# A change to a kernel

A Trainium2 kernel in raw Bass. Each change is traced through the code before it is run; then its result is given, and at the end why.

## The inputs

From the reference program:

~~~python
kernel_name = 'mk_xattn_ffn_d2_seqx_r4_9f5bfe'
~~~

The reference program's inputs, by name, type and shape:

~~~text
x: float32 [8, 256, 512]
ctx_2048: float32 [8, 256, 512]
mask_SxS2_bc0: bool [256, 256]
mask_BxS2_bk0: bool [8, 256]
L0_xattn_Wq: float32 [512, 512]
L0_xattn_bq: float32 [512]
L0_xattn_Wk: float32 [128, 512]
L0_xattn_bk: float32 [128]
L0_xattn_Wv: float32 [128, 512]
L0_xattn_bv: float32 [128]
L0_xattn_Wo: float32 [512, 512]
L0_xattn_bo: float32 [512]
L0_ffn_w1: float32 [1365, 512]
L0_ffn_w3: float32 [1365, 512]
L0_ffn_w2: float32 [512, 1365]
L1_ffn_router_w: float32 [32, 512]
L1_ffn_gate_w: float32 [32, 192, 512]
L1_ffn_up_w: float32 [32, 192, 512]
L1_ffn_down_w: float32 [32, 512, 192]
~~~

## The kernel

This version passes the check below. Parts that the changes do not touch are left out, as marked.

~~~python
from contextlib import ExitStack
import numpy as np
import concourse.bass as bass
from concourse import mybir
F32 = mybir.dt.float32
F16 = mybir.dt.float16
I32 = mybir.dt.int32
U32 = mybir.dt.uint32
U8 = mybir.dt.uint8
ALU = mybir.AluOpType
ACT = mybir.ActivationFunctionType
AX = mybir.AxisListType
P = 128
BATCH, SEQ, DM = 8, 256, 512
TOKENS = BATCH * SEQ
TT = SEQ // P
FT = DM // P
HEADS, GROUPS, HD = 32, 8, 16
HPG = HEADS // GROUPS
KVW = GROUPS * HD
HIDDEN = int(2 * DM * 4 / 3)
HT = -(-HIDDEN // P)
HPAD = HT * P
HPAIRS = -(-HT // 2)
EXPERTS, INTER, TOPK = 32, 192, 4
TILES = TOKENS // P
BS = 256
NBLK = TOKENS * TOPK // BS + EXPERTS - 1
SLOTS = NBLK * BS
EPS = 1e-5
MASKED = -60000.0
ZERO_RUN = 504
ZERO_RUNS = SLOTS * 2 * DM // (P * BATCH * ZERO_RUN)
ROW_PAD = 4 * HD
ROW_MAX = ROW_PAD + 1
ROWS_A = ROW_MAX
ROWS_B = ROW_MAX + 3
G_SCALE = 1.0 / 64.0
P_SCALE = 256.0
HI, LO = 0, 1
PASSES = ((HI, HI), (HI, LO), (LO, HI))
def pair_width(hp):
    return min(2, HT - 2 * hp) * SEQ
def pick(view, n):
    if isinstance(n, int):
        return view[n]
    names = " ".join("bcde"[:len(view.shape) - 2])
    return view[bass.ds(n, 1)].rearrange(f"o a {names} -> (o a) {names}")
def early(n):
    return isinstance(n, int) and n < 2
# ... lines 51 to 66 left out
def build(nc, x_d, ctx_d, ctxT_d, mq_d, mk_d, pad_d, wq_d, bq_d, wk_d, bk_d, wv_d, bv_d, wo_d, bo_d,
          w1_d, w3_d, w2_d, rw_d, gu_d, da_d, db_d, out_d):
    def dram(name, shape, dt):
        return nc.dram_tensor(name, shape, dt, kind="Internal").ap()
# ... lines 71 to 80 left out
    with ctx:
        def sb(name, shape, dt, scope=ctx):
            return scope.enter_context(nc.sbuf_tensor(name, shape, dt))
        def sem(name):
            return ctx.enter_context(nc.semaphore(name))
        bank = ctx.enter_context(nc.psum_tensor("bank", [P, 8, 512], F32))
# ... lines 87 to 99 left out
def dense_layers(nc, dense, sb, sem, bank, ident, ident16, ones16, route_w, route_e,
# ... lines 101 to 103 left out
    def t(name, shape, dt, scope=dense):
        return sb(name, shape, dt, scope)
    wq16 = t("wq16", [P, 2, FT, DM], F16)
    wk16 = t("wk16", [P, 2, FT, KVW], F16)
# ... lines 108 to 116 left out
    bk_col = t("bk_col", [KVW, 1], F32)
# ... lines 118 to 130 left out
    xnf = t("xnf", [P, TT, DM], F32)
    xTf16 = t("xTf16", [P, 2, FT, SEQ], F16)
    ctxT_raw = t("ctxT_raw", [P, FT, SEQ], F32)
    ctxT16 = t("ctxT16", [P, 2, FT, SEQ], F16)
    q16 = t("q16", [P, 2, FT, SEQ], F16)
    k16 = t("k16", [KVW, 2, SEQ], F16)
# ... lines 137 to 145 left out
    v_ones = t("v_ones", [P, TT, GROUPS, 32], F32)
# ... lines 147 to 150 left out
    xn = t("xn", [P, TT, DM], F32)
# ... lines 152 to 157 left out
    nothing = t("nothing", [1, 3], F32)
    eps_col = t("eps_col", [P, TT], F32)
    probs = t("probs", [P, 8, 1024], F32)
# ... lines 161 to 176 left out
    lg_neg = t("lg_neg", [P, TT], F32)
    lg_exp = t("lg_exp", [P, TT, EXPERTS], F32)
# ... lines 179 to 194 left out
    S_SCALE = float(np.float32(1.0) / np.sqrt(np.float32(DM)))
    LN2, LN3, LN4 = range(3)
    T_ATTN_OUT, T_FFN, T_ROUTER = range(3)
    UNITS_B, UNITS_A = 16, 32
    A_IN_FFN = {2: (2, 2), 3: (2, 2), 4: (3, 3), 5: (3, 3)}
    A_BEFORE_DOWN, A_AFTER_DOWN, A_AFTER_S = range(20, 24), range(24, 28), range(28, 32)
    DVE_FRONT_STEPS, DVE_BACK_STEPS, POOL_BACK_STEPS = 5, 28, 3
    def a_in_ffn(hp, place):
        first = sum(sum(n) for h, n in A_IN_FFN.items() if h < hp)
        here = A_IN_FFN.get(hp, (0, 0))
        first += here[0] * place
        return range(first, first + here[place])
    class Chain:
        def __init__(self, eng, sem_, per, b):
            self.eng, self.sem, self.per, self.b, self.n = eng, sem_, per, b, 0
        def then(self, ins, alone=False):
            self.n += 1
            ins.then_inc(self.sem, 1)
            if alone:
                wait_apart(self.eng, self.sem, self.b * self.per + self.n)
            else:
                self.eng.wait_ge(self.sem, self.b * self.per + self.n)
        def end(self):
            assert self.n == self.per, self.n
    def wait_apart(dve, semaphore, value):
        dve.wait_ge(semaphore, value)
        dve.memset(nothing[:, 0:1], 0.0)
    def all_steps(eng, front, step):
        front(0)
        with eng.Fori(0, BATCH - 1) as b:
            step(b, True)
        step(BATCH - 1, False)
    block = dense.enter_context(nc.Block())
    @block.sync
    def _(sp):
        def sp_wait(semaphore, value):
            value = sp.snap(value)
            sp.wait_ge(s["ones_set"], 5)
            sp.wait_ge(semaphore, value)
        def rows(dram, b):
            return pick(dram.rearrange("(b t p) c -> b p t c", b=BATCH, p=P), b)
        def load_x(b):
            sp.dma_start(xin[:], pick(x_d, b).rearrange("(t p) d -> p t d", p=P)).then_inc(s["x_loaded"], 16)
        def load_ctx(b):
            sp.dma_start(ctx_raw[:], pick(ctx_d, b).rearrange("(t p) d -> p t d", p=P)).then_inc(s["ctx_loaded"], 16)
        def load_ctxT(b):
            sp.dma_start(ctxT_raw[:], pick(ctxT_d, b).rearrange("(t p) k -> p t k", p=P)
                         ).then_inc(s["ctxT_loaded"], 16)
        def stack_keys_queries(c):
            sp.wait_ge(s["k_split"], c + 1)
            for part in (HI, LO):
                sp.dma_start(k_dram[part], k16[:, part, :]).then_inc(s["k_stored"], 16)
            sp.wait_ge(s["k_stored"], c * 32 + 32)
            for i, part in enumerate((HI, LO, HI, LO)):
# ... lines 249 to 254 left out
            for part in (HI, LO):
                sp.dma_start(q_dram[part].rearrange("(t p) q -> p t q", p=P),
                             q16[:, part]).then_inc(s["q_stored"], 16)
            sp.wait_ge(s["q_stored"], c * 32 + 32)
            for i, part in enumerate((HI, HI, LO, LO)):
                sp.dma_start(q_stack[i * HD:(i + 1) * HD],
                             q_dram[part].rearrange("(h d) q -> d h q", d=HD)).then_inc(s["q_stacked"], 16)
        def stack_maxima(c):
            sp.wait_ge(s["m_split"], c + 1)
            sp.dma_start(m_dram.rearrange("i h q -> h i q"), m16[:]).then_inc(s["m_stored"], 16)
            sp.wait_ge(s["m_stored"], c * 16 + 16)
            for tt in range(TT):
                sp.dma_start(q_stack[ROW_MAX:ROW_MAX + 3, :, tt * P:(tt + 1) * P],
                             m_dram[:, tt * HEADS:(tt + 1) * HEADS, :]).then_inc(s["m_stacked"], 16)
        def front(c):
            stack_keys_queries(c)
            sp.wait_ge(s["ctxT_lo"], c + 1)
            load_ctxT(c + 1)
            sp.wait_ge(s["biased"], c + 1)
            sp.wait_ge(s["xf_ready"], 2 * c + 2)
            load_x(c + 1)
            stack_maxima(c)
# ... lines 277 to 311 left out
    def _(pool):
        def context_low(c):
            pool.wait_ge(s["ctxT_hi"], c + 1)
            pool.tensor_tensor(ctxT16[:, LO], ctxT_raw[:], ctxT16[:, HI], ALU.subtract).then_inc(s["ctxT_lo"], 1)
        def front_deviation(c):
            pool.wait_ge(s["f_stats"], c + 1)
            pool.tensor_tensor(var_epsf[:], momentsf[:, :, 1], eps_col[:], ALU.add).then_inc(s["poolf_step"], 1)
            pool.wait_ge(s["poolf_step"], c + 1)
            pool.tensor_tensor(rstdf[:], var_epsf[:], neg_half[:], ALU.pow).then_inc(s["f_rstd"], 1)
        def add_bias(c):
            pool.tensor_tensor(xres[:], xin[:], bo_row[:].unsqueeze(1).to_broadcast([P, TT, DM]),
                               ALU.add).then_inc(s["biased"], 1)
        def front(c):
            context_low(c)
            front_deviation(c)
            add_bias(c)
        def step(b, front_too):
            steps = Chain(pool, s["pool_step"], POOL_BACK_STEPS, b)
            def inverse_deviation(ln):
                pool.wait_ge(s["stats_ready"], b * 3 + ln + 1)
                steps.then(pool.tensor_tensor(var_eps[:], moments[:, :, 1], eps_col[:], ALU.add))
                pool.tensor_tensor(rstd[:], var_eps[:], neg_half[:], ALU.pow).then_inc(s["rstd_ready"], 1)
# ... lines 334 to 336 left out
            pool.wait_ge(s["ctx_hi"], b + 1)
            pool.tensor_tensor(ctx16[:, LO], ctx_raw[:], ctx16[:, HI], ALU.subtract).then_inc(s["ctx_lo"], 1)
            inverse_deviation(LN2)
            if front_too:
# ... lines 341 to 363 left out
    @block.scalar
    def _(act):
        def front_high(c):
            for i in range(2):
                act.wait_ge(s["f_transposed"], c * 2 + i + 1)
                act.copy(xTf16[:, HI, 2 * i:2 * i + 2, :].rearrange("p t n -> p (t n)"),
                         bank[:, 7 - i, :]).then_inc(s["f_hi"], 1)
        def queries_high(c, hts):
            for ht in hts:
                act.wait_ge(s["q_ready"], c * FT + ht // 2 * 2 + 2)
                act.activation(q16[:, HI, ht], bank[:, 7 - ht // 2, (ht % 2) * SEQ:(ht % 2 + 1) * SEQ],
                               ACT.Identity, bias=bq_col[:, ht:ht + 1]).then_inc(s["q_hi"], 1)
        def front(c):
            front_high(c)
            queries_high(c, range(FT))
        def step(b, front_too):
            def high_part(which, first_bank):
                for i in range(2):
                    act.wait_ge(s["transposed"], b * 6 + 2 * which + i + 1)
                    act.copy(xT16[:, HI, 2 * i:2 * i + 2, :].rearrange("p t n -> p (t n)"),
                             bank[:, first_bank + i, :]).then_inc(s["hi_ready"], 1)
            for u in range(UNITS_B):
                if u >= 8:
                    act.wait_ge(s["pv_done"], b * 4 + (u - 8) // 4 + 1)
                act.wait_ge(s["b_ready"], b * UNITS_B + u + 1)
                act.activation(probs[:, u % 8], bank[:, 2 * (u % 2):2 * (u % 2) + 2, :].rearrange("p a n -> p (a n)"),
                               ACT.Exp, scale=1.0 / 4.0).then_inc(s["exp_done"], 1)
                if u in (10, UNITS_B - 1):
                    gg = 0 if u == 10 else 1
                    act.wait_ge(s["pv_done"], b * 4 + 2 * gg + 2)
                    act.copy(attn_raw[:, gg].rearrange("p r n -> p (r n)"),
                             bank[:, 4:6, :].rearrange("p a n -> p (a n)")).then_inc(s["raw_kept"], 1)
            if front_too:
                front_high(b + 1)
            high_part(T_ATTN_OUT, 4)
            if front_too:
                queries_high(b + 1, range(FT))
            high_part(T_FFN, 2)
            for hp in range(HPAIRS + 1):
                if hp < HPAIRS:
                    w = pair_width(hp)
# ... lines 405 to 415 left out
            def rows_high(ln):
                for tt in range(TT):
                    act.wait_ge(s["xn_ready"], b * 6 + 2 * ln + tt + 1)
                    act.copy(xs16[:, tt, HI], xn[:, tt]).then_inc(s["rows_hi"], 1)
            act.wait_ge(s["xn_stored"], b * 16 + 16)
            rows_high(LN3)
# ... lines 422 to 426 left out
                act.wait_ge(s["p_ready"], b * FT + et + 1)
                act.copy(p16[:, HI, et], p32[:, et]).then_inc(s["p_hi"], 1)
            rows_high(LN4)
            high_part(T_ROUTER, 0)
            act.wait_ge(s["lmax_ready"], b + 1)
            for tt in range(TT):
                act.activation(lg_exp[:, tt], bank[:, 4, tt * EXPERTS:(tt + 1) * EXPERTS], ACT.Exp,
                               bias=lg_neg[:, tt:tt + 1],
                               accum_out=lg_sum[:, tt:tt + 1]).then_inc(s["lexp_ready"], 1)
        all_steps(act, front, step)
    @block.tensor
    def _(pe):
        def three(out, left, right, n):
            for i in range(n):
                for j, (lp, rp) in enumerate(PASSES):
                    last = pe.matmul(out, left(lp, i), right(rp, i), start=(i == 0 and j == 0),
                                     stop=(i == n - 1 and j == 2))
            return last
        def turn(src, banks, signal, before=()):
            for ft in range(FT):
                if ft == 2:
                    for semaphore, value in before:
                        pe.wait_ge(semaphore, value)
                for tt in range(TT):
                    last = pe.transpose(
                        bank[:, banks[ft // 2], (ft % 2) * SEQ + tt * P:(ft % 2) * SEQ + (tt + 1) * P],
                        src[:, tt, ft * P:(ft + 1) * P], ident[:])
                if ft % 2 == 1:
                    last.then_inc(s[signal], 1)
        def keys_values(c):
            pe.wait_ge(s["ctxT_hi"], c + 1)
            pe.wait_ge(s["ctxT_lo"], c + 1)
            three(bank[0:KVW, 6, 0:SEQ], lambda p, i: wk16[:, p, i, :], lambda p, i: ctxT16[:, p, i, :],
                  FT)
            for kt in range(TT):
                last = three(bank[:, 6, SEQ + kt * KVW:SEQ + (kt + 1) * KVW],
                             lambda p, i: ctxT16[:, p, i, kt * P:(kt + 1) * P],
                             lambda p, i: wv16[:, p, i, :], FT)
            last.then_inc(s["v_ready"], 1)
        def turn_front(c):
            pe.wait_ge(s["xf_ready"], c * 2 + 2)
            turn(xnf, (7, 6), "f_transposed", before=((s["k_split"], c + 1), (s["v_placed"], c + 1)))
        def queries(c, hts):
            pe.wait_ge(s["f_lo"], c * 2 + 2)
            for ht in hts:
                three(bank[:, 7 - ht // 2, (ht % 2) * SEQ:(ht % 2 + 1) * SEQ],
                      lambda p, i: wq16[:, p, i, ht * P:(ht + 1) * P],
                      lambda p, i: xTf16[:, p, i, :], FT).then_inc(s["q_ready"], 1)
        def stacked(c):
            pe.wait_ge(s["k_stacked"], c * 80 + 80)
            pe.wait_ge(s["q_stacked"], c * 64 + 64)
        def scores_a(c, units):
            for u in units:
# ... lines 480 to 485 left out
                for r in range(2):
                    h = HPG * g + 2 * half + r
                    last = pe.matmul(out[:, r * SEQ:(r + 1) * SEQ],
                                     q_stack[0:ROWS_A, h, qt * P:(qt + 1) * P],
                                     k_stack[0:ROWS_A, g, :], start=False, stop=True,
                                     skip_group_check=True)
                last.then_inc(s["a_ready"], 1)
        def turn_maxima(c):
            pe.wait_ge(s["a_reduced"], c * UNITS_A + UNITS_A)
            pe.transpose(bank[:, 6, 0:P], neg_max[:].rearrange("p t h -> p (t h)"),
                         ident[:]).then_inc(s["m_turned"], 1)
        def front(c):
            keys_values(c)
            turn_front(c)
            queries(c, range(FT))
            stacked(c)
            scores_a(c, range(UNITS_A))
            turn_maxima(c)
        def step(b, front_too):
            c = b + 1
            def scores_b(u):
                gg, kt, j = u // 8, u // 4 % 2, u % 4
                g = 4 * gg + j
                if u >= 2:
                    pe.wait_ge(s["exp_done"], b * UNITS_B + u - 1)
                for half in range(2):
                    out = bank[:, 2 * (u % 2) + half, :]
                    pe.matmul(out.rearrange("p (a n) -> p a n", a=2), ident16[:],
                              mask_k[:, kt, :].unsqueeze(1).to_broadcast([P, 2, SEQ]), start=True, stop=True)
                    h = HPG * g + 2 * half
                    last = pe.matmul(out, k_stack[0:ROWS_B, g, kt * P:(kt + 1) * P],
                                     q_stack[0:ROWS_B, h:h + 2, :].rearrange("k h q -> k (h q)"),
                                     start=False, stop=True, skip_group_check=True)
                last.then_inc(s["b_ready"], 1)
            def pv(quartet):
                gg, kt = quartet // 2, quartet % 2
                pe.wait_ge(s["exp_done"], b * UNITS_B + 4 * quartet + 4)
                if quartet == 2:
                    pe.wait_ge(s["raw_kept"], b * 2 + 1)
                for half in range(2):
                    for j in range(4):
                        last = pe.matmul(bank[32 * j:32 * j + 32, 4 + half, :], v_ones[:, kt, 4 * gg + j, :],
                                         probs[:, 4 * (quartet % 2) + j, half * 512:(half + 1) * 512],
                                         start=(kt == 0), stop=(kt == TT - 1), tile_position=(0, 32 * j))
                last.then_inc(s["pv_done"], 1)
            pe.wait_ge(s["m_stacked"], b * 32 + 32)
            for u in range(UNITS_B):
                scores_b(u)
                if u in (5, 9, 13):
                    pv((u - 5) // 4)
            pv(3)
            if front_too:
                keys_values(c)
            pe.wait_ge(s["raw_kept"], b * 2 + 2)
            for qt in range(TT):
                for gg in range(2):
                    for r in range(HPG):
                        last = pe.transpose(bank[:, 2 * qt + gg, r * P:(r + 1) * P],
                                            attn_raw[:, gg, r, qt * P:(qt + 1) * P], ident[:])
                    last.then_inc(s["o_turned"], 1)
            if front_too:
                turn_front(c)
            pe.wait_ge(s["o_ready"], b * 4 + 4)
            turn(xn, (4, 5), "transposed")
            if front_too:
                queries(c, (0, 1))
            pe.wait_ge(s["lo_ready"], b * 6 + 2)
            for tt in range(TT):
                three(bank[:, tt, :], lambda p, i: xT16[:, p, i, tt * P:(tt + 1) * P],
                      lambda p, i: wo16[:, p, i, :], FT).then_inc(s["wo_ready"], 1)
            if front_too:
                queries(c, (2, 3))
# ... lines 558 to 560 left out
            for hp in range(HPAIRS):
# ... lines 562 to 565 left out
                for which, (w, signal) in enumerate(((w1t, "up1_ready"), (w3t, "up3_ready"))):
                    for a in range(pair_width(hp) // SEQ):
                        h0 = (2 * hp + a) * P
                        for ft in range(FT):
                            for part in (HI, LO):
                                last = pe.matmul(bank[:, 2 * (hp % 2) + which, a * SEQ:(a + 1) * SEQ],
                                                 w[:, ft, h0:h0 + P], xT16[:, part, ft, :],
                                                 start=(ft == 0 and part == HI), stop=(ft == FT - 1 and part == LO))
                    last.then_inc(s[signal], 1)
                    if front_too:
                        scores_a(c, a_in_ffn(hp, which))
# ... lines 577 to 579 left out
            for tt in range(TT):
                for ht in range(HT):
                    for part in (HI, LO):
                        last = pe.matmul(bank[:, 4 + tt, :], g16[:, part, ht, tt * P:(tt + 1) * P], w2t[:, ht, :],
                                         start=(ht == 0 and part == HI), stop=(ht == HT - 1 and part == LO))
                last.then_inc(s["down_ready"], 1)
            if front_too:
                scores_a(c, A_AFTER_DOWN)
            pe.wait_ge(s["rows_lo"], b * 4 + 2)
            pe.wait_ge(s["ctx_lo"], b + 1)
            for et in range(FT):
                three(bank[:, et, :], lambda p, i: ctx16[:, p, i, et * P:(et + 1) * P],
                      lambda p, i: xs16[:, i, p, :], TT).then_inc(s["s_ready"], 1)
            if front_too:
                scores_a(c, A_AFTER_S)
            for et in range(FT):
                pe.wait_ge(s["p_lo"], b * FT + et + 1)
                for tt in range(TT):
# ... lines 598 to 601 left out
                    if et == FT - 1:
                        last.then_inc(s["ch_ready"], 1)
                if et == 1 and front_too:
                    turn_maxima(c)
            pe.wait_ge(s["xn_ready"], b * 6 + 6)
            turn(xn, (0, 1), "transposed")
            pe.wait_ge(s["lo_ready"], b * 6 + 6)
            for tt in range(TT):
                last = three(bank[:, 4, tt * EXPERTS:(tt + 1) * EXPERTS],
                             lambda p, i: xT16[:, p, i, tt * P:(tt + 1) * P], lambda p, i: rw16[:, p, i, :], FT)
            last.then_inc(s["logits_ready"], 1)
        all_steps(pe, front, step)
    @block.vector
    def _(dve):
        def context_high(c):
            dve.wait_ge(s["ctxT_loaded"], c * 16 + 16)
            dve.tensor_copy(ctxT16[:, HI], ctxT_raw[:]).then_inc(s["ctxT_hi"], 1)
        def front_norm(c, steps):
            dve.wait_ge(s["x_loaded"], c * 16 + 16)
            for tt in range(TT):
                ins = dve.bn_stats(statsf[:, tt], xin[:, tt])
            steps.then(ins, alone=True)
            for tt in range(TT):
                ins = dve.bn_aggr(momentsf[:, tt], statsf[:, tt])
            ins.then_inc(s["f_stats"], 1)
            dve.wait_ge(s["f_rstd"], c + 1)
            for tt in range(TT):
                dve.tensor_scalar(xnf[:, tt], xin[:, tt], momentsf[:, tt, 0:1], rstdf[:, tt:tt + 1],
                                  ALU.subtract, ALU.mult).then_inc(s["xf_ready"], 1)
        def place_keys_values(c, steps):
            dve.wait_ge(s["v_ready"], c + 1)
            steps.then(dve.tensor_scalar(k16[:, HI], bank[0:KVW, 6, 0:SEQ], bk_col[:, 0:1], None, ALU.add))
            dve.scalar_tensor_tensor(out=k16[:, LO], in0=bank[0:KVW, 6, 0:SEQ], scalar=bk_col[:, 0:1],
                                     in1=k16[:, HI], op0=ALU.add, op1=ALU.subtract).then_inc(s["k_split"], 1)
            for kt in range(TT):
                ins = dve.tensor_tensor(v_ones[:, kt, :, 0:HD],
                                        bank[:, 6, SEQ + kt * KVW:SEQ + (kt + 1) * KVW].rearrange(
                                            "p (g d) -> p g d", d=HD),
                                        bv_row[:].rearrange("p (g d) -> p g d", d=HD), ALU.add)
            ins.then_inc(s["v_placed"], 1)
        def front_low(c):
            for i in range(2):
                dve.wait_ge(s["f_hi"], c * 2 + i + 1)
                dve.tensor_tensor(xTf16[:, LO, 2 * i:2 * i + 2, :].rearrange("p t n -> p (t n)"),
                                  bank[:, 7 - i, :],
                                  xTf16[:, HI, 2 * i:2 * i + 2, :].rearrange("p t n -> p (t n)"),
                                  ALU.subtract).then_inc(s["f_lo"], 1)
        def queries_low(c, hts):
            for ht in hts:
                dve.wait_ge(s["q_hi"], c * FT + ht // 2 * 2 + 2)
                dve.scalar_tensor_tensor(out=q16[:, LO, ht],
                                         in0=bank[:, 7 - ht // 2, (ht % 2) * SEQ:(ht % 2 + 1) * SEQ],
                                         scalar=bq_col[:, ht:ht + 1], in1=q16[:, HI, ht], op0=ALU.add,
                                         op1=ALU.subtract).then_inc(s["q_split"], 1)
        def reduce_a(c, units):
            for u in units:
                g, half, qt = u // 4, u // 2 % 2, u % 2
                h = HPG * g + 2 * half
                dve.wait_ge(s["a_ready"], c * UNITS_A + u + 1)
                dve.tensor_reduce(neg_max[:, qt, h:h + 2], bank[:, 6 + u % 2, :].rearrange("p (r n) -> p r n", r=2),
                                  AX.X, ALU.max, negate=True).then_inc(s["a_reduced"], 1)
        def split_maxima(c, steps):
            dve.wait_ge(s["m_turned"], c + 1)
            turned = bank[0:TT * HEADS, 6, 0:P]
            steps.then(dve.tensor_copy(m16[:, 0], turned))
            steps.then(dve.tensor_tensor(m_rest[:], turned, m16[:, 0], ALU.subtract))
            steps.then(dve.tensor_copy(m16[:, 1], m_rest[:]))
            dve.tensor_tensor(m16[:, 2], m_rest[:], m16[:, 1], ALU.subtract).then_inc(s["m_split"], 1)
        def front(c):
            steps = Chain(dve, s["front_step"], DVE_FRONT_STEPS, c)
            context_high(c)
            front_norm(c, steps)
            place_keys_values(c, steps)
            front_low(c)
            queries_low(c, range(FT))
            reduce_a(c, range(UNITS_A))
            split_maxima(c, steps)
            steps.end()
        def step(b, front_too):
            c = b + 1
            front_steps = Chain(dve, s["front_step"], DVE_FRONT_STEPS, c)
            steps = Chain(dve, s["dve_step"], DVE_BACK_STEPS, b)
            def layer_norm(ln, fill=None):
                for tt in range(TT):
                    ins = dve.bn_stats(stats[:, tt], res[:, tt])
                steps.then(ins, alone=True)
                for tt in range(TT):
                    ins = dve.bn_aggr(moments[:, tt], stats[:, tt])
                ins.then_inc(s["stats_ready"], 1)
                if fill:
                    fill()
                dve.wait_ge(s["rstd_ready"], b * 3 + ln + 1)
                for tt in range(TT):
                    dve.tensor_scalar(xn[:, tt], res[:, tt], moments[:, tt, 0:1], rstd[:, tt:tt + 1],
                                      ALU.subtract, ALU.mult).then_inc(s["xn_ready"], 1)
            def low_part(which, first_bank):
                for i in range(2):
                    dve.wait_ge(s["hi_ready"], b * 6 + 2 * which + i + 1)
                    dve.tensor_tensor(xT16[:, LO, 2 * i:2 * i + 2, :].rearrange("p t n -> p (t n)"),
                                      bank[:, first_bank + i, :],
                                      xT16[:, HI, 2 * i:2 * i + 2, :].rearrange("p t n -> p (t n)"),
                                      ALU.subtract).then_inc(s["lo_ready"], 1)
# ... lines 704 to 716 left out
                dve.tensor_tensor(xn[:, qt, gg * SEQ:(gg + 1) * SEQ].rearrange("p (j r d) -> p r j d", j=4, r=HPG),
                                  ps[:, :, :, 0:HD],
                                  inv_sum[:, i].unsqueeze(3).to_broadcast([P, HPG, 4, HD]),
                                  ALU.mult).then_inc(s["o_ready"], 1)
            if front_too:
                front_low(c)
            low_part(T_ATTN_OUT, 4)
            if front_too:
                queries_low(c, (0, 1))
            dve.wait_ge(s["biased"], b + 1)
            dve.wait_ge(s["x3_stored"], b * 16 + 16)
            for tt in range(TT):
                dve.wait_ge(s["wo_ready"], b * 2 + tt + 1)
                dve.tensor_tensor(res[:, tt], bank[:, tt, :], xres[:, tt], ALU.add).then_inc(s["x1_ready"], 1)
            dve.wait_ge(s["x1_ready"], b * 2 + 2)
            layer_norm(LN2)
# ... lines 733 to 777 left out
            for tt in range(TT):
                dve.wait_ge(s["ch_ready"], b * 2 + tt + 1)
                dve.scalar_tensor_tensor(out=res[:, tt], in0=bank[:, 4 + tt, :], scalar=1.0 / P_SCALE,
                                         in1=res[:, tt], op0=ALU.mult, op1=ALU.add).then_inc(s["x3_ready"], 1)
            dve.wait_ge(s["x3_ready"], b * 2 + 2)
            layer_norm(LN4)
            low_part(T_ROUTER, 0)
            dve.wait_ge(s["logits_ready"], b + 1)
            dve.tensor_reduce(lg_neg[:], bank[:, 4, 0:TT * EXPERTS].rearrange("p (t e) -> p t e", t=TT), AX.X,
                              ALU.max, negate=True).then_inc(s["lmax_ready"], 1)
            dve.wait_ge(s["lexp_ready"], b * 2 + 2)
            steps.then(dve.reciprocal(lg_inv[:], lg_sum[:]))
            for tt in range(TT):
                ins = dve.tensor_scalar(lg_prob[:, tt], lg_exp[:, tt], lg_inv[:, tt:tt + 1], None, ALU.mult)
            steps.then(ins, alone=True)
# ... lines 793 to 807 left out
        dve.memset(neg_max[:], 0.0).then_inc(s["ones_set"], 1)
        dve.memset(v_ones[:], 1.0).then_inc(s["ones_set"], 1)
        dve.wait_ge(s["ones_set"], 5)
        dve.memset(nothing[:, 1:2], 0.0).then_inc(s["x3_stored"], 16)
        dve.memset(nothing[:, 2:3], 0.0).then_inc(s["xn_stored"], 16)
        all_steps(dve, front, step)
def prepare(nc, scope, sb, sem, bank, ident, ident16, ones16, wq16, wk16, wv16, wo16, rw16, w1t, w3t, w2t,
# ... lines 815 to 817 left out
    def t(name, shape, dt):
        return sb(name, shape, dt, scope)
# ... lines 820 to 840 left out
    TAIL = HIDDEN - (HT - 1) * P
    with nc.Block() as block:
        @block.sync
        def _(sp):
            sp.wait_ge(w2_zeroed, 1)
            sp.dma_start(w2_raw[:, 0:HT - 1, :],
                         w2_d[0:(HT - 1) * P].rearrange("(t p) d -> p t d", p=P)).then_inc(ternary_loaded[2], 16)
            sp.dma_start(w2_raw[0:TAIL, HT - 1, :], w2_d[(HT - 1) * P:HIDDEN]).then_inc(ternary_loaded[2], 16)
            sp.dma_start(w3_raw[:], w3_d).then_inc(ternary_loaded[1], 16)
            sp.wait_ge(pad_made, 1)
            sp.dma_start(padbias_dram, pad16[:]).then_inc(pad_stored, 16)
            sp.wait_ge(pad_stored, 16)
        @block.scalar
        def _(act):
            act.dma_start(w1_raw[:], w1_d).then_inc(ternary_loaded[0], 16)
            for i, (src, _, _) in enumerate(split):
                act.dma_start(raw[i][:], src).then_inc(ws_loaded, 16)
            act.wait_ge(ws_loaded, 16 * len(split))
            for i, (_, dst, _) in enumerate(split):
                act.copy(dst[:, HI], raw[i][:]).then_inc(w_hi, 1)
        @block.gpsimd
        def _(pool):
# ... lines 863 to 869 left out
            pool.dma_start(bq_col[:], bq_d).then_inc(small_loaded, 16)
            pool.dma_start(bk_col[:], bk_d).then_inc(small_loaded, 16)
            pool.dma_start(bv_row[:], bv_d.to_broadcast([P, KVW])).then_inc(small_loaded, 16)
            pool.dma_start(bo_row[:], bo_d.to_broadcast([P, DM])).then_inc(small_loaded, 16)
            pool.wait_ge(pool_made, 1)
# ... lines 875 to 881 left out
        def _(pe):
            pe.wait_ge(sums_made, 4)
            pe.matmul(bank[:, 0, 0:3], ones32[:], sums[:], start=True, stop=True).then_inc(totals_made, 1)
        @block.vector
        def _(dve):
            count = [0]
            def step(ins):
                count[0] += 1
                ins.then_inc(pre_step, 1)
                dve.wait_ge(pre_step, count[0])
# ... lines 892 to 899 left out
            dve.tensor_scalar(mask_k[:], mk_raw[:].bitcast(U8), MASKED, None, ALU.mult)
            dve.tensor_scalar(pad16[:], pad_raw[:].bitcast(U8), MASKED, None, ALU.mult).then_inc(pad_made, 1)
            flat = [w1_raw[:].rearrange("p t n -> p (t n)"), w3_raw[:].rearrange("p t n -> p (t n)"),
                    w2_raw[:].rearrange("p t n -> p (t n)")]
            chunks = [FT * HIDDEN // 140, FT * HIDDEN // 140, 44]
            for i in range(3):
                dve.wait_ge(ternary_loaded[i], 32 if i == 2 else 16)
                n = flat[i].shape[1] // chunks[i]
                step(dve.tensor_reduce(part_sums[:, i, 0:n], flat[i].rearrange("p (n c) -> p n c", c=chunks[i]),
                                       AX.X, ALU.add, apply_absolute_value=True))
                dve.tensor_reduce(sums[:, i:i + 1], part_sums[:, i, 0:n], AX.X, ALU.add).then_inc(sums_made, 1)
            dve.wait_ge(totals_made, 1)
            step(dve.tensor_scalar(scales[:], bank[:, 0, 0:3], 1.0 / (HIDDEN * DM), None, ALU.mult))
# ... lines 913 to 925 left out
def expert_layer(nc, scope, sb, sem, bank, ident16, ones16, route_w, route_e, gu_d, da_d, db_d, x3_dram,
                 xn_dram, slots_dram, y_dram, eid_dram, out_d):
    def t(name, shape, dt):
        return sb(name, shape, dt, scope)
    GU = 2 * INTER
# ... lines 931 to 934 left out
    before = t("before", [P, P], F16)
# ... lines 936 to 962 left out
    NY = 8
# ... lines 964 to 983 left out
        def gate_up_weights(n, u):
            e = sp.value_load(eids[0:1, bass.ds(n, 1)], min_val=0, max_val=EXPERTS - 1)
            if not early(n):
                sp.wait_ge(s["gu_lo"], n - 1)
            sp.dma_start(gu_raw[:, u], gu_d[bass.ds(e, 1)].rearrange("o p t n -> (o p) t n")).then_inc(gu_loaded[u], 16)
        def down_weights(n, u):
            e = sp.value_load(eids[0:1, bass.ds(n, 1)], min_val=0, max_val=EXPERTS - 1)
            if not early(n):
                sp.wait_ge(s["dn_lo"], n - 1)
            sp.dma_start(dn_raw[:, u, 0], da_d[bass.ds(e, 1)].rearrange("o p n -> (o p) n")).then_inc(dn_loaded[u], 16)
            sp.dma_start(dn_raw[64:P, u, 1], db_d[bass.ds(e, 1)].rearrange("o p n -> (o p) n")).then_inc(dn_loaded[u], 16)
        def tokens(n, u):
            if not early(n):
                sp.wait_ge(s["x_turned"], 2 * n - 2)
            src = pick(slots_dram.rearrange("(n t p) c -> n p t c", n=NBLK, p=P), n)
            sp.dma_start(xg[:, u], src).then_inc(xg_loaded[u], 16)
# ... lines 1000 to 1023 left out
    def _(pool):
# ... lines 1025 to 1037 left out
        for tile in range(TILES):
            for k in range(TOPK):
                c = tile * TOPK + k
                pool.indirect_dma_start(out=slots_dram,
                                        out_offset=bass.IndirectOffsetOnAxis(ap=slot_u[:, c:c + 1], axis=0),
                                        in_=rows16[:, tile, :], in_offset=None).then_inc(s["scattered"], 16)
        def split_down(n, u):
            if not (isinstance(n, int) and n >= NBLK - 2):
                pool.wait_ge(s["dn_hi"], n + 3)
                pool.tensor_tensor(dn16[:, u, LO], dn_raw[:, u], dn16[:, u, HI], ALU.subtract).then_inc(s["dn_lo"], 1)
        def split_h(n, u):
            pool.wait_ge(s["h_hi"], n + 1)
            pool.tensor_tensor(h16[:, u, LO], h32[:, u], h16[:, u, HI], ALU.subtract).then_inc(s["h_lo"], 1)
        split_down(-2, 0)
        split_down(-1, 1)
# ... lines 1053 to 1063 left out
        def split(n, u):
            act.wait_ge(gu_loaded[u], n * 8 + 16 - 8 * u)
            if not early(n):
                act.wait_ge(s["gate_ready"], n - 1)
            act.copy(gu16[:, u, HI], gu_raw[:, u]).then_inc(s["gu_hi"], 1)
            act.wait_ge(s["x_turned"], n * 2 + 1)
            act.copy(xgT[:, u, HI].rearrange("p t n -> p (t n)"), bank[:, 0, :].bitcast(F16)).then_inc(s["xT_hi"], 1)
        def gate(n, u):
            act.wait_ge(s["gate_ready"], n + 1)
            act.activation(silu_g[:, u, 0:BS], bank[:, 2 + 2 * u, 0:BS], ACT.Silu)
            act.activation(silu_g[64:P, u, BS:2 * BS], bank[0:64, 3 + 2 * u, 0:BS], ACT.Silu).then_inc(s["silu_done"], 1)
            act.wait_ge(s["h_ready"], n + 1)
            act.copy(h16[:, u, HI], h32[:, u]).then_inc(s["h_hi"], 1)
        def store(n, u):
            act.wait_ge(y_stored[u], n * 8 + 16 - 8 * u)
            act.wait_ge(s["y_ready"], n * 2 + 1)
            act.copy(y32[:, u, 0], bank[:, 6, :]).then_inc(s["y_act"], 1)
            act.wait_ge(s["y_act"], n + 1)
            act.wait_ge(s["y_dve"], n + 1)
            dst = pick(y_dram.rearrange("(n t p) c -> n p t c", n=NBLK, p=P), n)
            act.dma_start(dst, y32[:, u]).then_inc(y_stored[u], 16)
        pipeline(act, split, gate, store)
    @block.tensor
    def _(pe):
# ... lines 1088 to 1094 left out
        for tile in range(TILES):
            last = pe.matmul(bank[0:EXPERTS, 1, 0:1], member[:, tile, :], ones16[:, 0:1], start=(tile == 0),
                             stop=(tile == TILES - 1))
        last.then_inc(s["counted"], 1)
        pe.wait_ge(s["blocks_ready"], 1)
        pe.matmul(bank[:, 2, 0:2 * EXPERTS], blocks_row[:], starts_ends[:], start=True,
                  stop=True).then_inc(s["based"], 1)
        def turn(n, u):
            pe.wait_ge(xg_loaded[u], n * 8 + 16 - 8 * u)
            if not (isinstance(n, int) and n < 1):
                pe.wait_ge(s["xT_hi"], n)
                pe.wait_ge(s["xT_lo"], n)
            for part in (HI, LO):
                for ft in range(FT):
                    for tt in range(TT):
                        last = pe.transpose(bank[:, part, :].bitcast(F16)[:, ft * BS + tt * P:ft * BS + (tt + 1) * P],
                                            xg[:, u, tt, part * DM + ft * P:part * DM + (ft + 1) * P], ident16[:])
                last.then_inc(s["x_turned"], 1)
        def gate_up(n, u):
            pe.wait_ge(s["gu_lo"], n + 1)
            pe.wait_ge(s["xT_hi"], n + 1)
            pe.wait_ge(s["xT_lo"], n + 1)
            if not early(n):
                pe.wait_ge(s["h_ready"], n - 1)
            for m, out in enumerate((bank[:, 2 + 2 * u, 0:BS], bank[:, 2 + 2 * u, BS:2 * BS], bank[:, 3 + 2 * u, 0:BS])):
                for ft in range(FT):
                    for j, (lp, rp) in enumerate(PASSES):
                        last = pe.matmul(out, gu16[:, u, lp, ft, m * P:(m + 1) * P], xgT[:, u, rp, ft, :],
                                         start=(ft == 0 and j == 0), stop=(ft == FT - 1 and j == 2))
            last.then_inc(s["gate_ready"], 1)
        def down(n, u):
            pe.wait_ge(s["dn_lo"], n + 1)
            pe.wait_ge(s["h_lo"], n + 1)
            if not (isinstance(n, int) and n < 1):
                pe.wait_ge(s["y_act"], n)
                pe.wait_ge(s["y_dve"], n)
            for tt in range(TT):
                for kt in range(2):
                    for j, (lp, rp) in enumerate(PASSES):
                        last = pe.matmul(bank[:, 6 + tt, :], h16[:, u, lp, kt * BS + tt * P:kt * BS + (tt + 1) * P],
                                         dn16[:, u, rp, kt, :], start=(kt == 0 and j == 0), stop=(kt == 1 and j == 2))
                last.then_inc(s["y_ready"], 1)
# ... lines 1137 to 1141 left out
        def step(ins):
            count[0] += 1
            ins.then_inc(s["route_step"], 1)
            dve.wait_ge(s["route_step"], count[0])
# ... lines 1146 to 1176 left out
        def split_down(u):
            dve.tensor_copy(dn16[:, u, HI], dn_raw[:, u]).then_inc(s["dn_hi"], 1)
        def split(n, u):
            dve.wait_ge(s["gu_hi"], n + 1)
            dve.tensor_tensor(gu16[:, u, LO], gu_raw[:, u], gu16[:, u, HI], ALU.subtract).then_inc(s["gu_lo"], 1)
            dve.wait_ge(s["x_turned"], n * 2 + 2)
            dve.tensor_copy(xgT[:, u, LO].rearrange("p t n -> p (t n)"), bank[:, 1, :].bitcast(F16)).then_inc(s["xT_lo"], 1)
        def gate(n, u):
            dve.wait_ge(s["silu_done"], n + 1)
            dve.tensor_tensor(h32[:, u, 0:BS], silu_g[:, u, 0:BS], bank[:, 2 + 2 * u, BS:2 * BS], ALU.mult)
            dve.tensor_tensor(h32[64:P, u, BS:2 * BS], silu_g[64:P, u, BS:2 * BS], bank[64:P, 3 + 2 * u, 0:BS],
                              ALU.mult).then_inc(s["h_ready"], 1)
        def leave(n, u):
            dve.wait_ge(y_stored[u], n * 8 + 16 - 8 * u)
            dve.wait_ge(s["y_ready"], n * 2 + 2)
            dve.tensor_copy(y32[:, u, 1], bank[:, 7, :]).then_inc(s["y_dve"], 1)
            if not (isinstance(n, int) and n >= NBLK - 2):
                dve.wait_ge(dn_loaded[u], n * 16 + 64 - 16 * u)
                split_down(u)
# ... lines 1196 to 1208 left out
def kernel(x, ctx_2048, mask_SxS2_bc0, mask_BxS2_bk0, L0_xattn_Wq, L0_xattn_bq, L0_xattn_Wk, L0_xattn_bk,
# ... lines 1210 to 1213 left out
    def tiled(w):
        w = np.asarray(w).T
        return w.reshape(-1, P, w.shape[1]).transpose(1, 0, 2)
    def words(m):
        return np.ascontiguousarray(m).view(np.int32)
# ... lines 1219 to 1248 left out
    for name, a in arrays.items():
        given[name] = np.ascontiguousarray(a)
        args[name + "_d"] = nc.dram_tensor(name, given[name].shape, mybir.dt.from_np(given[name].dtype),
                                           kind="ExternalInput").ap()
    out = nc.dram_tensor("out", (TOKENS, DM), F32, kind="ExternalOutput").ap()
# ... lines 1254 to 1257 left out
~~~

## The check

Each version is built for the chip and then run in the instruction-level simulator with its race detector on. The run must end, and the outputs must be finite and agree with the reference within bounds. A version can fail by a data race, a semaphore race, a deadlock, NaN or inf, wrong values, a read of memory that it has not written, or a refusal by the build. The simulator fills memory that was never written with NaN and refuses most reads of bytes that still belong to an earlier tile.

## Change 1, to the kernel above

~~~diff
--- before.py
+++ after.py
@@ -367,11 +367,11 @@
             for i in range(2):
                 act.wait_ge(s["f_transposed"], c * 2 + i + 1)
                 act.copy(xTf16[:, HI, 2 * i:2 * i + 2, :].rearrange("p t n -> p (t n)"),
-                         bank[:, 7 - i, :]).then_inc(s["f_hi"], 1)
+                         bank[:, 5 - i, :]).then_inc(s["f_hi"], 1)
         def queries_high(c, hts):
             for ht in hts:
                 act.wait_ge(s["q_ready"], c * FT + ht // 2 * 2 + 2)
-                act.activation(q16[:, HI, ht], bank[:, 7 - ht // 2, (ht % 2) * SEQ:(ht % 2 + 1) * SEQ],
+                act.activation(q16[:, HI, ht], bank[:, 5 - ht // 2, (ht % 2) * SEQ:(ht % 2 + 1) * SEQ],
                                ACT.Identity, bias=bq_col[:, ht:ht + 1]).then_inc(s["q_hi"], 1)
         def front(c):
             front_high(c)
@@ -386,16 +386,16 @@
                 if u >= 8:
                     act.wait_ge(s["pv_done"], b * 4 + (u - 8) // 4 + 1)
                 act.wait_ge(s["b_ready"], b * UNITS_B + u + 1)
-                act.activation(probs[:, u % 8], bank[:, 2 * (u % 2):2 * (u % 2) + 2, :].rearrange("p a n -> p (a n)"),
+                act.activation(probs[:, u % 8], bank[:, 2 * (u % 3):2 * (u % 3) + 2, :].rearrange("p a n -> p (a n)"),
                                ACT.Exp, scale=1.0 / 4.0).then_inc(s["exp_done"], 1)
                 if u in (10, UNITS_B - 1):
                     gg = 0 if u == 10 else 1
                     act.wait_ge(s["pv_done"], b * 4 + 2 * gg + 2)
                     act.copy(attn_raw[:, gg].rearrange("p r n -> p (r n)"),
-                             bank[:, 4:6, :].rearrange("p a n -> p (a n)")).then_inc(s["raw_kept"], 1)
+                             bank[:, 6:8, :].rearrange("p a n -> p (a n)")).then_inc(s["raw_kept"], 1)
             if front_too:
                 front_high(b + 1)
-            high_part(T_ATTN_OUT, 4)
+            high_part(T_ATTN_OUT, 6)
             if front_too:
                 queries_high(b + 1, range(FT))
             high_part(T_FFN, 2)
@@ -456,20 +456,20 @@
         def keys_values(c):
             pe.wait_ge(s["ctxT_hi"], c + 1)
             pe.wait_ge(s["ctxT_lo"], c + 1)
-            three(bank[0:KVW, 6, 0:SEQ], lambda p, i: wk16[:, p, i, :], lambda p, i: ctxT16[:, p, i, :],
+            three(bank[0:KVW, 4, 0:SEQ], lambda p, i: wk16[:, p, i, :], lambda p, i: ctxT16[:, p, i, :],
                   FT)
             for kt in range(TT):
-                last = three(bank[:, 6, SEQ + kt * KVW:SEQ + (kt + 1) * KVW],
+                last = three(bank[:, 4, SEQ + kt * KVW:SEQ + (kt + 1) * KVW],
                              lambda p, i: ctxT16[:, p, i, kt * P:(kt + 1) * P],
                              lambda p, i: wv16[:, p, i, :], FT)
             last.then_inc(s["v_ready"], 1)
         def turn_front(c):
             pe.wait_ge(s["xf_ready"], c * 2 + 2)
-            turn(xnf, (7, 6), "f_transposed", before=((s["k_split"], c + 1), (s["v_placed"], c + 1)))
+            turn(xnf, (5, 4), "f_transposed", before=((s["k_split"], c + 1), (s["v_placed"], c + 1)))
         def queries(c, hts):
             pe.wait_ge(s["f_lo"], c * 2 + 2)
             for ht in hts:
-                three(bank[:, 7 - ht // 2, (ht % 2) * SEQ:(ht % 2 + 1) * SEQ],
+                three(bank[:, 5 - ht // 2, (ht % 2) * SEQ:(ht % 2 + 1) * SEQ],
                       lambda p, i: wq16[:, p, i, ht * P:(ht + 1) * P],
                       lambda p, i: xTf16[:, p, i, :], FT).then_inc(s["q_ready"], 1)
         def stacked(c):
@@ -506,10 +506,10 @@
             def scores_b(u):
                 gg, kt, j = u // 8, u // 4 % 2, u % 4
                 g = 4 * gg + j
-                if u >= 2:
-                    pe.wait_ge(s["exp_done"], b * UNITS_B + u - 1)
+                if u >= 3:
+                    pe.wait_ge(s["exp_done"], b * UNITS_B + u - 2)
                 for half in range(2):
-                    out = bank[:, 2 * (u % 2) + half, :]
+                    out = bank[:, 2 * (u % 3) + half, :]
                     pe.matmul(out.rearrange("p (a n) -> p a n", a=2), ident16[:],
                               mask_k[:, kt, :].unsqueeze(1).to_broadcast([P, 2, SEQ]), start=True, stop=True)
                     h = HPG * g + 2 * half
@@ -524,15 +524,15 @@
                     pe.wait_ge(s["raw_kept"], b * 2 + 1)
                 for half in range(2):
                     for j in range(4):
-                        last = pe.matmul(bank[32 * j:32 * j + 32, 4 + half, :], v_ones[:, kt, 4 * gg + j, :],
+                        last = pe.matmul(bank[32 * j:32 * j + 32, 6 + half, :], v_ones[:, kt, 4 * gg + j, :],
                                          probs[:, 4 * (quartet % 2) + j, half * 512:(half + 1) * 512],
                                          start=(kt == 0), stop=(kt == TT - 1), tile_position=(0, 32 * j))
                 last.then_inc(s["pv_done"], 1)
             pe.wait_ge(s["m_stacked"], b * 32 + 32)
             for u in range(UNITS_B):
                 scores_b(u)
-                if u in (5, 9, 13):
-                    pv((u - 5) // 4)
+                if u in (6, 10, 14):
+                    pv((u - 6) // 4)
             pv(3)
             if front_too:
                 keys_values(c)
@@ -546,7 +546,7 @@
             if front_too:
                 turn_front(c)
             pe.wait_ge(s["o_ready"], b * 4 + 4)
-            turn(xn, (4, 5), "transposed")
+            turn(xn, (6, 7), "transposed")
             if front_too:
                 queries(c, (0, 1))
             pe.wait_ge(s["lo_ready"], b * 6 + 2)
@@ -630,12 +630,12 @@
                                   ALU.subtract, ALU.mult).then_inc(s["xf_ready"], 1)
         def place_keys_values(c, steps):
             dve.wait_ge(s["v_ready"], c + 1)
-            steps.then(dve.tensor_scalar(k16[:, HI], bank[0:KVW, 6, 0:SEQ], bk_col[:, 0:1], None, ALU.add))
-            dve.scalar_tensor_tensor(out=k16[:, LO], in0=bank[0:KVW, 6, 0:SEQ], scalar=bk_col[:, 0:1],
+            steps.then(dve.tensor_scalar(k16[:, HI], bank[0:KVW, 4, 0:SEQ], bk_col[:, 0:1], None, ALU.add))
+            dve.scalar_tensor_tensor(out=k16[:, LO], in0=bank[0:KVW, 4, 0:SEQ], scalar=bk_col[:, 0:1],
                                      in1=k16[:, HI], op0=ALU.add, op1=ALU.subtract).then_inc(s["k_split"], 1)
             for kt in range(TT):
                 ins = dve.tensor_tensor(v_ones[:, kt, :, 0:HD],
-                                        bank[:, 6, SEQ + kt * KVW:SEQ + (kt + 1) * KVW].rearrange(
+                                        bank[:, 4, SEQ + kt * KVW:SEQ + (kt + 1) * KVW].rearrange(
                                             "p (g d) -> p g d", d=HD),
                                         bv_row[:].rearrange("p (g d) -> p g d", d=HD), ALU.add)
             ins.then_inc(s["v_placed"], 1)
@@ -643,14 +643,14 @@
             for i in range(2):
                 dve.wait_ge(s["f_hi"], c * 2 + i + 1)
                 dve.tensor_tensor(xTf16[:, LO, 2 * i:2 * i + 2, :].rearrange("p t n -> p (t n)"),
-                                  bank[:, 7 - i, :],
+                                  bank[:, 5 - i, :],
                                   xTf16[:, HI, 2 * i:2 * i + 2, :].rearrange("p t n -> p (t n)"),
                                   ALU.subtract).then_inc(s["f_lo"], 1)
         def queries_low(c, hts):
             for ht in hts:
                 dve.wait_ge(s["q_hi"], c * FT + ht // 2 * 2 + 2)
                 dve.scalar_tensor_tensor(out=q16[:, LO, ht],
-                                         in0=bank[:, 7 - ht // 2, (ht % 2) * SEQ:(ht % 2 + 1) * SEQ],
+                                         in0=bank[:, 5 - ht // 2, (ht % 2) * SEQ:(ht % 2 + 1) * SEQ],
                                          scalar=bq_col[:, ht:ht + 1], in1=q16[:, HI, ht], op0=ALU.add,
                                          op1=ALU.subtract).then_inc(s["q_split"], 1)
         def reduce_a(c, units):
@@ -720,7 +720,7 @@
                                   ALU.mult).then_inc(s["o_ready"], 1)
             if front_too:
                 front_low(c)
-            low_part(T_ATTN_OUT, 4)
+            low_part(T_ATTN_OUT, 6)
             if front_too:
                 queries_low(c, (0, 1))
             dve.wait_ge(s["biased"], b + 1)
~~~

### Trace

1. Hunks in order.
 - `front_high`, `queries_high`: ACT reads banks 5,4 instead of 7,6.
 - ACT `step`: `exp` reads pair `2*(u%3)`, so banks 0-5. The `attn_raw` copy reads 6,7. `high_part(T_ATTN_OUT, 6)`.
 - `keys_values`, `turn_front`, `queries`: PE writes banks 4 and 5 instead of 6 and 7.
 - `scores_b`: three bank pairs, with wait `exp_done >= b*16+u-2` from `u >= 3`.
 - `pv`: banks 6,7, issued after u = 6, 10, 14.
 - `turn(xn, (6, 7), "transposed")` for the attention output.
 - DVE `place_keys_values`, `front_low`, `queries_low`, `low_part(T_ATTN_OUT, 6)`: matching bank numbers.
 No SBUF buffer or semaphore is added. `scores_a`, `reduce_a` and `turn_maxima` stay on 6,7.

2. Front, c=0. `keys_values` fills bank 4, and `place_keys_values` reads bank 4. `turn(xnf, (5, 4))` writes bank 5 for ft 0,1, then waits `k_split >= 1` and `v_placed >= 1` before bank 4. Readers use `5 - i`: i=0 is bank 5, i=1 is bank 4, which agrees. `queries` waits `f_lo >= 2` before overwriting both. The pairs match on PE, ACT and DVE. `scores_a` then uses 6,7, which no earlier front stage now touches. Closed.

3. Do the three score pairs rotate correctly? u=0,1,2 take pairs 0-1, 2-3, 4-5. u=3 reuses 0-1 and waits `exp_done >= 16b+1`, so exp 0 is done. u=8 reuses 4-5 and waits 16b+6, so exps 0..5 are done, including u=5. u=15 reuses 0-1 and waits 16b+13, so exp 12 is done. ACT reads the same `u % 3`. Closed within a step.

4. Could the later `pv` deadlock? `pv(0)` follows `scores_b(6)`, which needs five exps; ACT first needs `pv_done` at u=8. `scores_b(10)` needs exp_done 16b+8, exps 0..7, none of which waits on `pv`. `pv(0)` needs four exps. `pv(1)` follows `scores_b(10)` and needs eight. ACT at u=10 waits `pv_done >= 4b+2`, which `pv(1)` gives. `scores_b(14)` needs twelve exps; exp 11 runs after the u=10 copy and needs only `pv_done` 4b+1. `pv(2)` needs exp 12 in count and `raw_kept >= 2b+1`. `pv(3)` needs sixteen; exp 15 needs only `pv_done` 4b+2. No cycle.

5. Banks 6,7 under `pv(0)`: the earlier users are `scores_a` and `turn_maxima`. `turn_maxima` waits `a_reduced >= 32c+32`. The turned bank 6 is read by `split_maxima`, whose `m_split` leads through SP's `stack_maxima` to `m_stacked`, which PE awaits at the start of the step. `pv(2)` waits `raw_kept`, signalled by the copy from 6:8. `turn(xn, (6, 7))` comes after `raw_kept >= 2b+2`. Covered.

6. Middle of a step with `front_too`. `keys_values(c)` writes bank 4 after `pv(3)`, which waited for all sixteen exps, so u=14's read of 4-5 is over. `turn(xn, (6, 7))` results are read by `low_part`; PE waits `lo_ready >= 6b+2` before the `wo` matmuls, so `scores_a` at hp=2 finds 6,7 free. Banks 4,5 hold the queries until `queries_low`; the down matmul then overwrites them. `scores_a` units in the FFN need the stacked queries, whose chain comes after the query split; the call of `stacked` in `step` and SP's wait on the split lie in left-out lines. Nothing printed contradicts that order.

7. Now the start of a step: who last used banks 4,5 before `scores_b(2)`? For b=0 it is the front's queries. Their readers feed the query stacks, which `stacked(0)` awaited through `q_stacked >= 64`. No fault there.

8. For b=1 the last user is step 0's router. PE writes `bank[:, 4, tt * EXPERTS:...]` and increments `logits_ready`. DVE reads it with `dve.tensor_reduce(lg_neg[:], bank[:, 4, 0:TT * EXPERTS]...)`, giving `lmax_ready`. ACT waits for that and reads bank 4 twice, into `lg_exp`, giving `lexp_ready`. Bank 5 is safe: DVE's read ends in `x3_ready`, before LN4, and PE awaits `xn_ready >= 6b+6`.

9. Does PE wait for those bank 4 reads? After `logits_ready` PE enters step 1: `m_stacked >= 64`, then `scores_b(0)` on 0-1 and `scores_b(1)` on 2-3, neither with a wait, then `scores_b(2)` on 4-5, which now has none either because of `if u >= 3`. In the earlier version bank 4 was first written by `pv(0)`, after `exp_done >= 16b+4`. Those exps stand behind both `lg_exp` activations in ACT's queue, which the Trainium skill calls strict FIFO, and ACT had waited on `lmax_ready`. That indirect order is gone for u=2.

10. Does `m_stacked` replace it? It depends on `m_split` of c=1, from `split_maxima`. PE issues `turn_maxima(c)` at `et == 1` of the channel loop, ahead of LN4 and the router. DVE's call of `split_maxima` in `step` is left out: it lies either before the printed `ch_ready` loop or after the printed softmax. If before, the chain `m_turned`, `m_split`, `m_stacked` contains neither `lmax_ready` nor `lexp_ready`, and nothing orders the write. If after the `lexp_ready` wait, both reads are ordered. The early place of `turn_maxima` speaks for the first.

11. What the unordered case does: the mask matmul of `scores_b(2)` with `start=True` covers all of bank 4 on every partition while DVE's reduce or ACT's exp reads columns 0..63. The Trainium skill says TensorE writing the same bank and quadrant that another engine reads is a collision, which the hardware does not arbitrate. The race detector should report the missing order.

12. Weighing. Bank renaming, the three-pair rotation, the `pv` timing and the front all agree. The one exposed access is `scores_b(2)` writing bank 4 from step 1 on, against the router's logits reads of the step before. Printed code gives no wait for it except possibly through an unseen placement of `split_maxima`. The forecast is a data race on PSUM bank 4, with some chance that the hidden order covers it.

Verdict before the run: it fails with a data race (chance of passing: 30 in 100).

### Result

The version failed with a data race.

~~~text
PsumBankConflict: PSUM bank conflict (core 0): DVE READ(bank) and the earlier PE WRITE(bank) both use PSUM bank 4, partitions 0-31, and nothing orders them: the earlier instruction is PE instruction #841 and engine DVE is only synchronized with PE instructions through #831.
Prior Instruction I-1063 :  PE Matmult out=[dt.float32@bank_set+2048:[[4096, 128], [1, 512]]] in=[dt.float16@q_stack_set+2048:[[8192, 68], [1, 512]], dt.float16@k_stack_set+512:[[2048, 68], [1, 128]]] start_tensor_calc=False stop_tensor_calc=True tile_size=(128, 128) tile_position=(0, 0) 
Current Instruction I-2950 : DVE TensorReduce wait:S[logits_ready]>=R[DVE_tmp_2523] out=[dt.float32@lg_neg_set:[[2, 128], [1, 2]]] in=[dt.float32@bank_set+2048:[[4096, 128], [32, 2], [1, 32]]] op=AluOpType.max axis=AxisListType.X negate=True  update:S[lmax_ready]++1
~~~

## Trying a fix

Step 9 found this. PE #841 writes bank 4 in scores_b(2): k_stack offset 512 and q_stack offset 2048 give g=2, h=8. I-2950 is the logits_ready reduction into lg_neg. Ordering through #831 precedes that write. PE must await lexp_ready at u=2.

~~~diff
--- before.py
+++ after.py
@@ -507,4 +507,6 @@
                 gg, kt, j = u // 8, u // 4 % 2, u % 4
                 g = 4 * gg + j
+                if u == 2:
+                    pe.wait_ge(s["lexp_ready"], b * 2)
                 if u >= 3:
                     pe.wait_ge(s["exp_done"], b * UNITS_B + u - 2)
~~~

Each step adds two to lexp_ready, so 2*b covers both ACT reads of the previous router; ACT's lmax_ready wait carries the DVE read too. At b=0 the count is zero. Those activations need nothing from PE's new step, so no cycle appears. The three-pair rotation stays. Remaining risk is a bank 4 to 7 access in left-out lines that this first race hid; the printed uses agree. Chance of passing: 87 in 100.

The patched version passed the check.

The passing run confirms that waiting for `lexp_ready` at u = 2 restores the lost order; the patched version was not run on a chip. It cures the fault: `scores_b(2)` now comes after the router's logits reads, and the three-pair rotation stays. "PE must await lexp_ready at u=2" is too strict: the same wait beside `m_stacked`, before the unit loop, would also do, but would hold units 0 and 1 too.

## Why change 1 failed

The Trainium skill's page on PSUM gives the rule: two engines may not use one bank and quadrant at once, and the hardware does not arbitrate. Before the change, `pv(0)` was the next writer of bank 4, behind `exp_done >= b * UNITS_B + 4`; ACT's queue and its `lmax_ready` wait carried the order. On a chip the matmul may also overwrite unread logits, so it is exposed to harm (not run).

The trace in hindsight. The forecast was right, and by the right cause. Steps 8 and 9 decided it, and they hold.

Step 4 is false in "`scores_b(6)`, which needs five exps": u - 2 = 4, so it needs `exp_done >= 16b+4`, four exps. The absence of a cycle still holds.

Step 10 left the order open, since it rested on the left-out place of `split_maxima`. The message settles that no hidden order covers the read. Step 11 named the mask matmul; the message names the score matmul after it in the same unit. The doubt in step 6 about left-out waits drew no complaint in the patched version.

To carry over. When a rotation over PSUM banks is widened and its first waits are dropped, check for each newly used bank which engine last read or wrote it, in the previous loop step too, and whether a lost semaphore wait had been ordering that access indirectly.
